# A change to a kernel

A Trainium2 kernel in raw Bass for eight cores. Each change is traced through the code before it is run; then its result is given, and at the end why.

## The inputs

The reference program's inputs, by name, type and shape, before any split over the cores:

~~~text
x: float32 [8, 256, 128]
ctx_1024: float32 [8, 256, 128]
g_xattn: float32 [4]
g_ffn: float32 [4]
L0_xattn_igate_kernel: float32 [384, 4]
L0_xattn_igate_bias: float32 [4]
L0_xattn_fgate_kernel: float32 [384, 4]
L0_xattn_fgate_bias: float32 [4]
L0_xattn_rms_scale: float32 [32]
L0_ffn_router_w: float32 [128, 8]
L0_ffn_w1: float32 [8, 128, 512]
L0_ffn_b1: float32 [8, 512]
L0_ffn_w2: float32 [8, 512, 128]
L0_ffn_b2: float32 [8, 128]
L0_ffn_gamma: float32 [8, 128]
L0_ffn_beta: float32 [8, 128]
L1_xattn_Wq: float32 [128, 128]
L1_xattn_Wk: float32 [128, 128]
L1_xattn_Wv: float32 [128, 128]
L1_ffn_router_w: float32 [32, 128]
L1_ffn_router_bias: float32 [32]
L1_ffn_gate_w: float32 [32, 128, 128]
L1_ffn_up_w: float32 [32, 128, 128]
L1_ffn_down_w: float32 [32, 128, 128]
L1_ffn_sgate_w: float32 [512, 128]
L1_ffn_sup_w: float32 [512, 128]
L1_ffn_sdown_w: float32 [128, 512]
L2_xattn_Wq: float32 [128, 128]
L2_xattn_Wkv: float32 [16, 128]
L2_xattn_Wc: float32 [128, 128]
L2_ffn_q_w: float32 [128, 128]
L2_ffn_q_b: float32 [128]
L2_ffn_k_w: float32 [128, 64]
L2_ffn_k_b: float32 [64]
L2_ffn_v_w: float32 [128, 64]
L2_ffn_v_b: float32 [64]
L2_ffn_o_w: float32 [128, 128]
L2_ffn_o_b: float32 [128]
L2_ffn_router_w: float32 [128, 8]
L2_ffn_router_b: float32 [8]
L2_ffn_w1: float32 [8, 128, 256]
L2_ffn_b1: float32 [8, 256]
L2_ffn_w2: float32 [8, 256, 128]
L2_ffn_b2: float32 [8, 128]
L3_xattn_Wq: float32 [128, 128]
L3_xattn_bq: float32 [128]
L3_xattn_Wk: float32 [128, 128]
L3_xattn_bk: float32 [128]
L3_xattn_Wv: float32 [128, 128]
L3_xattn_bv: float32 [128]
L3_ffn_gate_w: float32 [8, 128]
L3_ffn_lb_bias: float32 [8]
L3_ffn_w1: float32 [8, 128, 128]
L3_ffn_w2: float32 [8, 128, 128]
L3_ffn_cfc: float32 [128, 128]
L3_ffn_cproj: float32 [128, 128]
~~~

## The kernel

This version passes the check below. Parts that the changes do not touch are left out, as marked.

~~~python
from contextlib import ExitStack
import numpy as np
import concourse.bass as bass
from concourse import mybir
F32 = mybir.dt.float32
F16 = mybir.dt.float16
BF16 = mybir.dt.bfloat16
U32 = mybir.dt.uint32
ALU = mybir.AluOpType
ACT = mybir.ActivationFunctionType
X_AXIS = mybir.AxisListType.X
CORES = 8
P = 128
N, D = 256, 128
T = N // P
NHEAD = 16
BLK = 32
HG = P // BLK
GROUPS = NHEAD // HG
# ... lines 20 to 22 left out
SHIFT = 1024.0
W_SCALE = 64.0
# ... lines 25 to 30 left out
class Steps:
    def __init__(self, sem):
        self.sem, self.n = sem, 0
    def inc(self, ins):
        ins.then_inc(self.sem, 1)
        self.n += 1
    def link(self, eng, ins):
        ins.then_inc(self.sem, 1)
        self.n += 1
        eng.wait_ge(self.sem, self.n)
# ... lines 41 to 43 left out
    st = k.dve_steps
# ... lines 45 to 62 left out
def warm_up(nc, k, products, bank=5):
# ... lines 64 to 85 left out
class Loads:
# ... lines 87 to 91 left out
        self.s_hi, self.s_lo = k.sem("piece_hi"), k.sem("piece_lo")
        self.pieces = []
# ... lines 94 to 98 left out
    def whole(self, nc, sp, name, dst, src):
# ... lines 100 to 105 left out
    def make_hi(self, nc, act, p, part=0, parts=1, scale=True):
        _, _, n, at = self.pieces[p]
        if part == 0:
            act.wait_ge(self.s_piece[p % RING], 16 * (p // RING + 1))
        a, b = n * part // parts, n * (part + 1) // parts
        piece = self.k.ring[:, p % RING, a:b]
        ins = nc.scalar.activation(self.k.w_hi[:, at + a:at + b], piece, ACT.Copy, scale=W_SCALE)
        if scale:
            ins = nc.scalar.activation(piece, piece, ACT.Copy, scale=W_SCALE)
        if part == parts - 1:
            ins.then_inc(self.s_hi, 1)
    def make_lo(self, nc, pool, p, part=0, parts=1):
        _, _, n, at = self.pieces[p]
        if part == 0:
            pool.wait_ge(self.s_hi, p + 1)
        a, b = n * part // parts, n * (part + 1) // parts
        ins = nc.gpsimd.tensor_tensor(self.k.w_lo[:, at + a:at + b], self.k.ring[:, p % RING, a:b], self.k.w_hi[:, at + a:at + b],
                                      ALU.subtract)
        if part == parts - 1:
            ins.then_inc(self.s_lo, 1)
    def scale_lo(self, nc, dve, p):
        _, _, n, at = self.pieces[p]
# ... lines 128 to 162 left out
def mlstm(nc, k, prep):
    NH, HD = 4, 32
# ... lines 165 to 190 left out
    def tensor(pe):
# ... lines 192 to 212 left out
        def log_decay(r):
# ... lines 214 to 216 left out
            nc.tensor.matmul(lg[:, N:W3], sel, rows[:, P:N], start=False, stop=True, skip_group_check=True).then_inc(s_lg, 1)
        def weigh(r):
            pe.wait_ge(s_c, r + 1)
            c = cT[r % 2]
            nc.tensor.matmul(out[:, 0, r, :], c[:, 0:P], Vm[:, 0, r, :], start=True, stop=True)
            nc.tensor.matmul(out[:, 1, r, :], c[:, P:N], Vm[:, 0, r, :], start=True, stop=False)
            nc.tensor.matmul(out[:, 1, r, :], c[:, N:W3], Vm[:, 1, r, :], start=False, stop=True).then_inc(s_o, 1)
        def turn(i, src):
            for t in range(T):
                at = NH * (2 * i + t)
                ins = nc.tensor.transpose(cols_psum[:, at:at + NH], src[:, t * P:(t + 1) * P], k.ident[0:NH, 0:NH])
            ins.then_inc(s_tp, 1)
# ... lines 229 to 252 left out
    def scalar(act):
        st = k.act_steps
# ... lines 255 to 258 left out
        nc.scalar.activation(k.ctxT[:, :], k.ps[:, 5, 0:N], ACT.Copy).then_inc(s_ctx, 1)
# ... lines 260 to 263 left out
        nc.scalar.activation(soft, e1, ACT.Ln, bias=1.0).then_inc(s_soft, 1)
        nc.scalar.preload_act_table_set("exp_and_others")
        nc.scalar.activation(k.tanh_g[:, :], k.g_all, ACT.Tanh).then_inc(k.s_tanh, 1)
        L.make_hi(nc, act, 0, scale=False)
        act.wait_ge(s_top, 1)
        nc.scalar.activation(em, m_, ACT.Exp, scale=-1.0).then_inc(s_em, 1)
        L.make_hi(nc, act, 1, scale=False)
        act.wait_ge(s_cols, 1)
        for r in range(NH):
# ... lines 273 to 277 left out
            nc.scalar.activation(dT[r % 2][:, N:W3], lg[:, N:W3], ACT.Exp, bias=aT[:, 1, r:r + 1]).then_inc(s_d, 1)
        nc.scalar.preload_act_table_set("sqrt_and_others")
        L.make_hi(nc, act, 2, scale=False)
        act.wait_ge(s_n, 1)
        nc.scalar.activation(squares, out[:, :, :, 0:HD], ACT.Square).then_inc(s_sq, 1)
        L.make_hi(nc, act, 3, 0, 2, scale=False)
        act.wait_ge(s_ss, 1)
        nc.scalar.activation(ss, ss, ACT.Sqrt).then_inc(s_rs, 1)
        L.make_hi(nc, act, 3, 1, 2, scale=False)
# ... lines 287 to 292 left out
    def vector(dve):
        st = k.dve_steps
# ... lines 295 to 300 left out
        nc.vector.tensor_copy(k.identh[:, :], k.ident).then_inc(k.s_identh, 1)
# ... lines 302 to 307 left out
        nc.vector.scalar_tensor_tensor(e1, f_min, -1.0, f_min, ALU.mult, ALU.min).then_inc(s_abs, 1)
# ... lines 309 to 312 left out
        nc.vector.scalar_tensor_tensor(a_, k.ps[i_row, 6, 0:N], k.gate_b[i_row, 0:1], cs, ALU.add, ALU.subtract).then_inc(s_a, 1)
# ... lines 314 to 317 left out
        nc.vector.tensor_scalar(ntop, top, -1.0, None, ALU.mult).then_inc(s_ntop, 1)
# ... lines 319 to 324 left out
        for r in range(NH):
# ... lines 326 to 329 left out
            nc.vector.scalar_tensor_tensor(cT[r % 2], k.ps[:, r, 0:W3], SCALE, dT[r % 2], ALU.mult, ALU.mult).then_inc(s_c, 1)
        L.scale_lo(nc, dve, 1)
        dve.wait_ge(s_o, NH)
        summed = out[:, :, :, 0:HD]
        at = k.attn[:, :, :].rearrange("p t (h e) -> p t h e", h=NH)
# ... lines 335 to 351 left out
class Feed:
    def __init__(self, nc, k, tag, ln, E, K, kind, router, bias=None, guard=None):
        self.nc, self.k, self.tag, self.ln, self.E, self.K, self.kind = nc, k, tag, ln, E, K, kind
        self.router, self.bias, self.guard = router, bias, guard
        self.s_xh, self.s_xl, self.s_logits, self.s_arg, self.s_exp, self.s_G = k.feed_sems
        self.at = ("l0f", "l1f", "l2f", "l3f").index(tag) + 1
# ... lines 358 to 369 left out
    def turned_scalar(self, act):
        nc, k = self.nc, self.k
        for t in range(T):
            act.wait_ge(k.ln_tp, T * self.ln + t + 1)
            nc.scalar.activation(k.xh[:, t * P:(t + 1) * P], turned(k, self.ln, t), ACT.Copy).then_inc(self.s_xh, 1)
            nc.scalar.activation(k.xnT[:, t * P:(t + 1) * P], turned(k, self.ln, t), ACT.Copy).then_inc(k.ln_T, 1)
        nc.scalar.preload_act_table_set("gelu_and_others" if self.kind == "softmax_top" else "exp_and_others")
    def inputs_vector(self, dve):
        k = self.k
        for t in range(T):
            dve.wait_ge(k.ln_T, T * self.ln + t + 1)
            cols = slice(t * P, (t + 1) * P)
            self.nc.vector.tensor_tensor(k.xl[:, cols], k.xnT[:, cols], k.xh[:, cols], ALU.subtract).then_inc(self.s_xl, 1)
# ... lines 383 to 388 left out
    def exp_scalar(self, act):
# ... lines 390 to 392 left out
        elif self.kind == "sigmoid":
            self.nc.scalar.activation(self.ex, self.raw, ACT.Exp, scale=-1.0).then_inc(self.s_exp, 1)
# ... lines 395 to 398 left out
    def pick_vector(self, dve):
        nc, st, E, K = self.nc, self.k.dve_steps, self.E, self.K
# ... lines 401 to 411 left out
        if self.kind == "softmax_top":
            nc.vector.tensor_tensor(self.one, self.top[:, :, 0], self.top[:, :, 1], ALU.subtract)
            st.link(dve, nc.vector.tensor_tensor(self.ex, logits, self.top[:, :, 0:1].to_broadcast([P, T, E]), ALU.subtract))
            nc.vector.scalar_tensor_tensor(self.ex, self.one.unsqueeze(2).to_broadcast([P, T, E]), 0.5, self.ex,
                                           ALU.mult, ALU.add).then_inc(self.s_arg, 1)
        elif self.kind != "sigmoid":
            nc.vector.tensor_tensor(self.ex, logits, self.top[:, :, 0:1].to_broadcast([P, T, E]), ALU.subtract).then_inc(self.s_arg, 1)
# ... lines 419 to 423 left out
    def weigh_vector(self, dve, midway=None, scale=1.0):
        nc, k, st, E = self.nc, self.k, self.k.dve_steps, self.E
# ... lines 426 to 428 left out
        if self.kind == "softmax_top":
            st.link(dve, nc.vector.scalar_tensor_tensor(pm, ex, 1.0, self.mask, ALU.add, ALU.mult))
            dve.wait_ge(k.s_tanh, 1)
            nc.vector.tensor_scalar(k.G[:, :, 0:E], pm, 0.5, scale, ALU.mult, ALU.mult).then_inc(self.s_G, 1)
            dve.wait_ge(self.s_G, self.at)
# ... lines 434 to 450 left out
        nc.vector.scalar_tensor_tensor(k.G[:, :, 0:E], pm, scale, by_token, ALU.mult, ALU.mult).then_inc(self.s_G, 1)
        dve.wait_ge(self.s_G, self.at)
    def up(self, pe, out, col):
        nc, k = self.nc, self.k
        at = k.up_at[self.tag] + col
# ... lines 456 to 458 left out
def normed_experts(nc, k, ln, prep=(), packs=()):
# ... lines 460 to 471 left out
    s_up, s_act, s_xb, s_R, s_var, s_std, s_rs, s_fw, s_gtp, s_gT, s_beta = [k.sem(f"{tag}_{n}") for n in (
        "up", "hidden", "residual", "summed", "var", "var_eps", "rstd", "gated_rstd", "gates_tp", "gates_T", "beta")]
    s_dn, k.l0f_var = k.l0f_downs, s_var
    bank = lambda e, b: k.ps[:, b, 0:N]
    down = lambda e: k.ps[:, 4 + e % R, 0:N].rearrange("p (t d) -> p t d", t=T)
    def tensor(pe):
# ... lines 478 to 493 left out
        for e in range(E + 1):
# ... lines 495 to 500 left out
            if e == 2:
                pe.wait_ge(f.s_G, f.at)
# ... lines 503 to 512 left out
    def guard(act, e):
        act.wait_ge(s_var, e + 1)
        nc.scalar.activation(frs[e % 2], fmv[e % 2][:, :, 1], ACT.Identity, bias=k.norm_eps).then_inc(s_std, 1)
    def scalar(act):
# ... lines 517 to 521 left out
        for e in range(E):
            if e >= R:
                act.wait_ge(s_dn, e - R + 1)
            for b in range(NF):
                i = e * NF + b
                act.wait_ge(s_up, i + 1)
                nc.scalar.activation(H[e % R][:, b, :], k.ps[:, b, 0:N], ACT.Gelu, bias=b1[:, i:i + 1],
                                     scale=1.0 / W_SCALE).then_inc(s_act, 1)
# ... lines 530 to 533 left out
            if e == 2:
                act.wait_ge(s_gtp, 1)
                nc.scalar.activation(gT, k.ps[0:E, 6, 0:N], ACT.Copy).then_inc(s_gT, 1)
# ... lines 537 to 539 left out
        nc.scalar.activation(frs[1], fmv[1][:, :, 1], ACT.Sqrt, bias=k.norm_eps).then_inc(s_std, 1)
    def pool(pool):
# ... lines 542 to 550 left out
        for e in range(E):
            if e + 2 < E:
                residual(e + 2)
            if e < E - 1:
# ... lines 555 to 557 left out
                if e == 0:
                    pool.wait_ge(f.s_G, f.at)
                nc.gpsimd.tensor_tensor(fw[e % 2], frs[e % 2], k.G[:, :, e:e + 1].rearrange("p t e -> p (t e)"), ALU.mult).then_inc(s_fw, 1)
    def vector(dve):
        st = k.dve_steps
# ... lines 563 to 566 left out
        f.weigh_vector(dve, scale=k.tanh_g[:, 1:2])
        for p in (2, 3):
            L.scale_lo(nc, dve, p)
        def stats(e):
            dve.wait_ge(s_dn, e + 1)
            dve.wait_ge(s_xb, e + 1)
            nc.vector.tensor_tensor(Rs[e % 2], down(e), xb[e % 2], ALU.add).then_inc(s_R, 1)
# ... lines 574 to 601 left out
            if e:
                weighted(e - 1)
    return dict(tensor=tensor, scalar=scalar, gpsimd=pool, vector=vector)
# ... lines 605 to 611 stand in the diff
        self.RAW = self.LAG + 2
        self.s_up, self.s_act, self.s_raw, self.s_dn, self.s_sum, self.s_Gtp, self.s_GT, self.s_b2 = [k.sem(f"{tag}_{n}") for n in (
            "up", "act", "hidden", "down", "added", "gates_tp", "gates_T", "output_bias")]
# ... lines 615 to 619 left out
        self.scale = k.tanh_mix[:, 0:1] if kind == "gelu" else k.tanh_g[:, gi:gi + 1]
# ... lines 621 to 654 left out
    def down(self, pe, u):
        nc, k = self.nc, self.k
        if u == 0:
            pe.wait_ge(k.loads.s[self.tag + "_dn"], 16)
# ... lines 659 to 662 left out
        if u >= 2:
            pe.wait_ge(self.s_sum, u - 1)
# ... lines 665 to 677 left out
        k.loads.need(pe, self.tag, (max(b for _, bs in banks for b in bs) + 1) * P - 1)
# ... lines 679 to 683 left out
        for bank, blocks in banks:
# ... lines 685 to 687 left out
    def turn_gates(self, pe):
        nc, k, f = self.nc, self.k, self.f
        pe.wait_ge(f.s_G, f.at)
# ... lines 691 to 693 left out
    def scalar(self, act):
# ... lines 695 to 697 left out
        for s in self.steps():
            if s < U:
                bank, n = self.banks(s)[0][0], self.cols(s)
                act.wait_ge(self.s_up, per * s + 1)
                if self.kind == "gelu":
                    if s >= self.RAW:
                        act.wait_ge(self.s_dn, s - self.RAW + 1)
                    for i in range(2):
                        b = self.units[s][0] * 2 + i
                        nc.scalar.activation(self.raw[s % self.RAW][:, i * N:(i + 1) * N], k.ps[:, bank, i * N:(i + 1) * N],
                                             ACT.Gelu, bias=self.b1[:, b:b + 1], scale=1.0 / W_SCALE).then_inc(self.s_act, 1)
                else:
                    if s >= 2:
                        act.wait_ge(self.s_raw, s - 1)
                    nc.scalar.activation(self.sg[s % 2][:, 0:n], k.ps[:, bank, 0:n],
                                         ACT.Silu if self.kind == "swiglu" else ACT.Relu, scale=1.0 / W_SCALE).then_inc(self.s_act, 1)
            if self.b2 is not None and s == self.LAG + 1:
                act.wait_ge(self.s_Gtp, 1)
                nc.scalar.activation(k.GTf[0:8, :], k.ps[0:8, 5, 0:N], ACT.Copy).then_inc(self.s_GT, 1)
            for p in [p for at, p in self.make if at == s]:
                k.loads.make_hi(nc, act, p)
# ... lines 719 to 727 stand in the diff
        nc, k, n = self.nc, self.k, self.cols(u)
        dve.wait_ge(self.s_act, u + 1)
        dve.wait_ge(self.s_up, len(self.banks(0)) * (u + 1))
        if u >= self.RAW:
            dve.wait_ge(self.s_dn, u - self.RAW + 1)
        nc.vector.scalar_tensor_tensor(self.raw[u % self.RAW][:, 0:n], k.ps[:, self.banks(u)[-1][0], 0:n], 1.0 / W_SCALE,
                                       self.sg[u % 2][:, 0:n], ALU.mult, ALU.mult).then_inc(self.s_raw, 1)
    def add(self, dve, u):
        nc, k, st = self.nc, self.k, self.k.dve_steps
        dve.wait_ge(self.s_dn, u + 1)
        last = u == len(self.units) - 1
        for n, blocks in enumerate(self.sums(u)):
            g = blocks[0][0] // 2 if self.kind == "gelu" else blocks[0][0] - len(self.shared_experts())
            for t in range(T):
# ... lines 742 to 744 left out
                if last and n == len(self.sums(u)) - 1 and self.done is not None:
                    ins.then_inc(self.done, 1)
# ... lines 747 to 749 left out
            elif n == len(self.sums(u)) - 1:
                ins.then_inc(self.s_sum, 1)
                dve.wait_ge(self.s_sum, u + 1)
# ... lines 753 to 755 left out
        nc, k, f, st, U = self.nc, self.k, self.f, self.k.dve_steps, len(self.units)
# ... lines 757 to 797 left out
        ins = nc.scalar.activation(a.V[:, t, :, 0:a.dv], values_psum(k, a, bank, t), ACT.Copy)
    return ins
class ContextKeys:
    def __init__(self, nc, k, a, part, bank, place=None):
        self.nc, self.k, self.a, self.part, self.bank = nc, k, a, part, bank
        self.place = part if place is None else place
        self.s_p, self.s_hi, self.s_packed = a.key_sems[:3]
        self.groups = [(g, k.ps[:, bank, c:c + N]) for g, c in ((2 * part, 0), (2 * part + 1, N))] if part < 2 else None
    def tensor(self, pe):
        nc, k, a = self.nc, self.k, self.a
        pe.wait_ge(k.loads.s[a.in_sem], 16)
# ... lines 809 to 818 left out
    def scalar(self, act):
        nc, k, a = self.nc, self.k, self.a
        act.wait_ge(self.s_p, self.place + 1)
        if self.groups:
# ... lines 823 to 826 left out
            for g, kk in self.groups:
                hi = k.hi[:, 4 + g % 2, :]
# ... lines 829 to 834 left out
        ins.then_inc(self.s_hi, 1)
    def vector(self, dve):
# ... lines 837 to 839 left out
        dve.wait_ge(self.s_hi, self.place + 1)
        if a.after is not None:
            dve.wait_ge(a.after.s_place, a.PLACED)
        for g, kk in self.groups:
            hi = k.hi[:, 4 + g % 2, :]
# ... lines 845 to 849 left out
class ContextChoice:
    def __init__(self, nc, k, a, biased, banks):
        self.nc, self.k, self.a, self.biased, self.banks = nc, k, a, biased, banks
        self.s_p, self.s_hi = k.sem("choice_projected"), k.sem("choice_hi")
        self.kv = k.ps[:, banks[1], 0:T * 16].rearrange("p (t e) -> p t e", t=T)
    def tensor(self, pe):
        nc, k, a = self.nc, self.k, self.a
        pe.wait_ge(k.loads.s[a.in_sem], 16)
# ... lines 858 to 864 left out
    def scalar(self, act):
# ... lines 866 to 870 left out
        nc.scalar.activation(k.Vc[:, :, 0, :], self.kv[:, :, 8:16], ACT.Copy).then_inc(self.s_hi, 1)
        nc.scalar.activation(k.choice[:, :], k.ps[:, self.banks[0], 0:N], ACT.Copy).then_inc(self.s_hi, 1)
    def vector(self, dve):
        nc, k = self.nc, self.k
        dve.wait_ge(self.s_hi, 1)
        nc.vector.tensor_tensor(self.spread(1), self.keys(), self.spread(0), ALU.subtract)
        nc.vector.tensor_tensor(k.Vc[:, :, 1, :], self.kv[:, :, 8:16], k.Vc[:, :, 0, :], ALU.subtract)
        for a in self.biased:
            dve.wait_ge(k.loads.s[a.in_sem], 16)
            nc.vector.tensor_scalar(a.signed[:, 0:4], a.bias[:, 0:4], a.sign_q, None, ALU.mult)
            nc.vector.tensor_scalar(a.signed[:, 4:8], a.bias[:, 4:8], a.sign_k, k.shift_rows, ALU.mult, ALU.add).then_inc(a.s_sb, 1)
class Attention:
# ... lines 883 to 893 stand in the diff
        self.b_mx = self.b_rd = NHEAD * n
        self.b_st = self.b_ex = self.UNITS * n
        if bias is not None:
            self.s_sb, self.signed = k.sem(f"{tag}_signed_bias"), k.signed[:, 8 * (n % 2):8 * (n % 2) + 8]
        if keys == "ctx":
            self.key_sems = [k.sem(f"{tag}_keys_{n}") for n in ("projected", "hi", "packed", "placed")]
            self.s_place = self.key_sems[3]
        if self.own:
            self.s_v, self.s_vc = [k.sem(f"{tag}_values{x}") for x in ("", "_copied")]
        if self.mqa:
            self.select_sems()
# ... lines 905 to 911 stand in the diff
    def head(self, j):
        return slice(BLK * j, BLK * (j + 1))
    def place_keys(self, nc, sp):
        k = self.k
        sp.wait_ge(k.s_fill, 3)
        for g in range(GROUPS):
            sp.wait_ge(self.key_sems[2], g // 2 + 1)
            for j in range(HG):
# ... lines 920 to 922 left out
    def head_keys(self, g, j):
        return self.K[self.head(j), g, :] if self.own else self.k.KZ[:, 0 if self.mqa else g, j, :]
    def q_psum(self, g):
        return self.k.ps[:, (7, 5, 4, 7)[g], 0:N]
    def k_psum(self, g):
        return self.k.ps[:, (7, 5, 4, 7)[g], N:2 * N]
    def proj(self, pe, g):
        nc, k = self.nc, self.k
        if g == 3:
# ... lines 932 to 941 stand in the diff
        for t in range(T):
            out = k.ps[:, 7, t * P:t * P + nv]
            nc.tensor.matmul(out, k.xnT[:, t * P:(t + 1) * P], self.w["v"][:, 0:nv], start=True, stop=False)
            ins = nc.tensor.matmul(out, k.ones[0:1, :], self.bias_v[0:1, 0:nv], start=False, stop=True)
        ins.then_inc(self.s_v, 1)
    def max_scores(self, pe, g, js):
        nc, k = self.nc, self.k
        pe.wait_ge(self.s_prep, self.b_prep + g + 1)
        if self.keys == "ctx" and g == 0 and js[0] == 0:
            pe.wait_ge(self.s_place, self.PLACED)
        for j in js:
            if 4 * g + j >= 2:
                pe.wait_ge(self.s_rd, self.b_rd + 4 * g + j - 1)
            for t in range(T):
                ins = nc.tensor.matmul(k.ps[:, j % 2, t * N:(t + 1) * N], k.Qs[self.rows(j), g, t * P:(t + 1) * P],
                                       self.head_keys(g, j), start=True, stop=True)
            ins.then_inc(self.s_mx, 1)
    def turn(self, pe, g):
        nc, k = self.nc, self.k
        pe.wait_ge(self.s_nm, self.b_nm + g + 1)
        if g:
            pe.wait_ge(self.s_qa, self.b_qa + g)
        if g == 3:
            pe.wait_ge(self.s_ot, self.b_ot + 1)
        for t in range(T):
            ins = nc.tensor.transpose(self.MT[g][:, t * P:(t + 1) * P], k.NM[:, g % 2, t, :], k.identh[:, :])
        ins.then_inc(self.s_mt, 1)
    def scores_T(self, pe, u):
        nc, k, g, hc = self.nc, self.k, u // 2, u % 2
        if hc == 0:
            pe.wait_ge(self.s_qa, self.b_qa + g + 1)
        if g:
            pe.wait_ge(self.s_ex, self.b_ex + u - 1)
        elif hc == 1:
            pe.wait_ge(self.s_prep, self.b_prep + 3)
        for t in range(T):
            for j in (2 * hc, 2 * hc + 1):
# ... lines 979 to 996 stand in the diff
        for t in range(T):
            ins = nc.tensor.transpose(k.ps[:, 2 + t, g * P:(g + 1) * P], self.OS[g][:, t * P:(t + 1) * P], k.ident)
        if g == GROUPS - 1:
            ins.then_inc(self.s_otp, 1)
    def tensor(self, pe):
        nc, k = self.nc, self.k
        pe.wait_ge(self.k.loads.s[self.in_sem], 16)
# ... lines 1004 to 1013 left out
        self.max_scores(pe, 0, (0, 1))
        if self.keys == "ctx":
            self.proj(pe, 2)
        self.max_scores(pe, 0, (2, 3))
# ... lines 1018 to 1040 stand in the diff
        self.weigh(pe, GROUPS - 1)
        for g in (GROUPS - 2, GROUPS - 1):
            self.turn_out(pe, g)
    def proj_hi(self, act, g):
        nc, k = self.nc, self.k
# ... lines 1046 to 1052 stand in the diff
        if self.own:
            if g >= 2:
# ... lines 1055 to 1060 stand in the diff
            self.proj_hi(act, g)
        nc.scalar.preload_act_table_set("exp_and_others")
        if self.mqa:
            self.choice_scalar(act)
        if self.own:
            act.wait_ge(self.s_v, 1)
            values_copy(nc, k, self, 7).then_inc(self.s_vc, 1)
# ... lines 1068 to 1073 stand in the diff
                act.wait_ge(self.s_pv, self.b_pv + u // 2 - 1)
# ... lines 1075 to 1082 stand in the diff
                self.copy_out(act, u // 2 - 1)
        self.copy_out(act, 2)
        self.copy_out(act, 3)
        nc.scalar.preload_act_table_set("sqrt_and_others")
    def copy_out(self, act, g):
        act.wait_ge(self.s_pv, self.b_pv + g + 1)
        self.nc.scalar.activation(self.OS[g], self.OT[g], ACT.Copy).then_inc(self.s_ot, 1)
    def pack(self, dve, g):
        nc, k = self.nc, self.k
        dve.wait_ge(self.s_hi, self.b_hi + g + 1)
        if self.bias is None:
            ins = nc.vector.scalar_tensor_tensor(k.Qs[:, g, :], k.hi[:, g, :], self.sign_q, self.q_psum(g), ALU.mult, ALU.add)
        else:
            ins = nc.vector.scalar_tensor_tensor(k.Qs[:, g, :], self.q_psum(g), self.bias[:, g:g + 1], k.hi[:, g, :], ALU.add, ALU.add)
        if self.own:
            ins = nc.vector.scalar_tensor_tensor(self.K[:, g, :], self.k_psum(g), self.bias[:, 4 + g:5 + g],
                                                 k.hi[:, 4 + g % 2, :], ALU.add, ALU.add)
        if self.mqa and g == 0:
            for j in range(2, HG):
                ins = nc.vector.tensor_copy(k.KZ[self.head(j), 0, j, :], self.chosen_keys[self.head(j), :])
        ins.then_inc(self.s_prep, 1)
    def maxima(self, dve, g, js):
# ... lines 1105 to 1121 stand in the diff
        if g >= 2:
            dve.wait_ge(self.s_st, self.b_st + 2 * g - 2)
        nc.vector.tensor_tensor(k.Qaug[:, g % 2, :], self.MT[g], k.Qs[:, g, :], ALU.add).then_inc(self.s_qa, 1)
    def vector(self, dve):
        nc, k, st, dv = self.nc, self.k, self.k.dve_steps, self.dv
        if self.mqa:
            self.choice_vector(dve)
        self.pack(dve, 0)
        if self.own:
# ... lines 1131 to 1151 stand in the diff
        if self.done is not None:
            ins.then_inc(self.done, 1)
        else:
            st.link(dve, ins)
    def select_sems(self):
        k, tag = self.k, self.tag
        self.s_score, self.s_oh, self.s_ohtp, self.s_ohT, self.s_sel, self.s_chosen = [
            k.sem(f"{tag}_{x}") for x in ("context_scores", "onehot", "onehot_tp", "onehot_T", "selected", "chosen")]
# ... lines 1160 to 1164 left out
    def score_context(self, pe):
        nc, k = self.nc, self.k
        for t in range(T):
            nc.tensor.matmul(k.ps[:, 2 + t, 0:N], k.xnT[:, t * P:(t + 1) * P], k.choice[:, :], start=True, stop=True).then_inc(self.s_score, 1)
# ... lines 1169 to 1186 left out
    def choice_scalar(self, act):
        nc, k = self.nc, self.k
        act.wait_ge(self.s_ohtp, 1)
        nc.scalar.activation(k.P32[:, 1, 0:N].bitcast(F16), self.ohTp, ACT.Copy).then_inc(self.s_ohT, 1)
# ... lines 1191 to 1194 left out
        nc.scalar.activation(self.V[:, :, 0, 0:8], k.ps[:, 0, 0:T * 8].rearrange("p (t e) -> p t e", t=T),
                             ACT.Copy).then_inc(self.s_chosen, 1)
    def choice_vector(self, dve):
        nc, k, st = self.nc, self.k, self.k.dve_steps
# ... lines 1199 to 1213 left out
def attention_stage(nc, k, a, add, prep=(), pieces=(), after=None):
    def tensor(pe):
        ln_tensor(nc, k, pe, a.ln, prep, after)
        a.tensor(pe)
    def scalar(act):
# ... lines 1219 to 1228 stand in the diff
        k.dve_steps.link(dve, nc.vector.scalar_tensor_tensor(k.x[:, :, :], k.attn[:, :, :], k.tanh_g[:, add:add + 1], k.x[:, :, :],
                                                             ALU.mult, ALU.add))
    return dict(tensor=tensor, scalar=scalar, gpsimd=pool, vector=vector)
def projected_attention_stage(nc, k, a, add, w_out, later, prep=()):
    s_at = a.done
    s_tp, s_T, s_o = [k.sem(f"{a.tag}_{n}") for n in ("attn_tp", "attn_T", "projected")]
# ... lines 1235 to 1247 left out
    def scalar(act):
        ln_scalar(nc, k, act, a.ln, prep)
        a.scalar(act)
        act.wait_ge(s_tp, 1)
        nc.scalar.activation(k.attnT[:, :], k.ps[:, 0, 0:N], ACT.Copy).then_inc(s_T, 1)
# ... lines 1253 to 1258 stand in the diff
        dve.wait_ge(s_o, 1)
        k.dve_steps.link(dve, nc.vector.scalar_tensor_tensor(k.x[:, :, :], k.ps[:, 1, 0:N].rearrange("p (t d) -> p t d", t=T),
                                                             k.tanh_g[:, add:add + 1], k.x[:, :, :], ALU.mult, ALU.add))
    return dict(tensor=tensor, scalar=scalar, gpsimd=pool, vector=vector)
class Latent:
    def __init__(self, nc, k, a, w_out, b_out):
        self.nc, self.k, self.a, self.w_out, self.b_out = nc, k, a, w_out, b_out
        self.s_at = a.done
        self.s_tp, self.s_T, self.s_o, self.s_out = [k.sem(f"{a.tag}_{n}") for n in ("attn_tp", "attn_T", "projected", "tokens_T")]
        self.rows = NHEAD * a.dv
def latent_stage(nc, k, lat, g, prep=()):
# ... lines 1270 to 1282 left out
    def scalar(act):
# ... lines 1284 to 1286 left out
        nc.scalar.activation(k.attnT[0:rows, :], k.ps[0:rows, 0, 0:N], ACT.Copy).then_inc(lat.s_T, 1)
        act.wait_ge(lat.s_o, 1)
        nc.scalar.activation(k.xh[:, :], k.ps[:, 1, 0:N], ACT.Identity, bias=lat.b_out).then_inc(g.f.s_xh, T)
# ... lines 1290 to 1295 stand in the diff
        a.vector(dve)
        g.f.pads_vector(dve)
        dve.wait_ge(lat.s_out, 1)
        nc.vector.tensor_tensor(k.xl[:, :], k.xnT[:, :], k.xh[:, :], ALU.subtract).then_inc(g.f.s_xl, T)
# ... lines 1300 to 1311 left out
    out, at = {}, 0
# ... lines 1313 to 1316 left out
def program(nc, d, out):
    with ExitStack() as ctx:
        k = Ctx()
        k.d = d
        def sb(name, shape, dt=F32):
            return ctx.enter_context(nc.sbuf_tensor(name, shape, dt))
        k.sem = lambda name: ctx.enter_context(nc.semaphore(name))
        k.x, k.xn, k.ctx, k.attn = [sb(n, [P, T, D]) for n in ("x", "xn", "ctx", "attn")]
        k.xnT, k.ctxT, k.attnT = [sb(n, [P, N]) for n in ("xnT", "ctxT", "attnT")]
# ... lines 1326 to 1329 left out
        k.Qs, k.hi = sb("Qs", [P, GROUPS, N], F16), sb("hi", [P, GROUPS + 2, N], F16)
# ... lines 1331 to 1336 left out
        k.identh = sb("identh", [P, P], F16)
# ... lines 1338 to 1344 left out
        k.up_at, k.dn, at = {}, {}, [0, 0]
# ... lines 1346 to 1348 left out
        at = [0, 0]
# ... lines 1350 to 1354 left out
        k.Qaug, k.NM = sb("Qaug", [P, 2, N], F16), sb("NM", [P, 2, T, P], F16)
# ... lines 1356 to 1358 left out
        own_keys = k.PL[:, 2:3, :].rearrange("p a (g n) -> p (a g) n", g=GROUPS)
        k.shift_zeros = k.NM[:, :, :, :].rearrange("p r t n -> p (r t n)")
        k.PH_f32, k.PL_f32 = [b[:, :, :].rearrange("p a b -> p (a b)").bitcast(F32) for b in (k.PH, k.PL)]
        V4 = k.PH_f32[:, 4 * N:8 * N].rearrange("p (t h e) -> p t h e", t=T, h=NHEAD)
        k.signed = sb("signed", [P, 16])
        k.G, k.GTf = sb("G", [P, T, 32]), sb("GTf", [8, N])
        k.misc, k.small, k.idx_i = sb("misc", [P, 480]), sb("small", [P, 128]), sb("idx_i", [P, T * 8], U32)
# ... lines 1366 to 1377 stand in the diff
        k.loads = Loads(nc, k)
        pairs = lambda a, b: [(e, e + 1) for e in range(a, b, 2)]
        l1, l2, l3 = [k.loads.first[t] for t in ("l1f", "l2f", "l3f")]
        att = [Attention(nc, k, 0, "l1x", 2, 8, 8, float(1 / np.sqrt(8.0)), w["l1x"], context_keys, V8, "l1x", "ctx"),
               Attention(nc, k, 1, "l2x", 4, 8, 8, float(1 / np.sqrt(8.0)), w["l2x"], None, V1, "l2x", "chosen", done=k.sem("l2x_attn")),
               Attention(nc, k, 2, "l2m", 5, 4, 4, 0.5, w["l2m"], own_keys, V4, "l2m", "own", bias=w["l2m"]["bias"],
# ... lines 1384 to 1400 stand in the diff
                  attention_stage(nc, k, att[0], 2, [ContextChoice(nc, k, att[1], att[2:], (0, 1))], (4, 5, 6), k.l0f_var),
                  gated_stage(nc, k, 3, gated[0], late[0:1]),
                  projected_attention_stage(nc, k, att[1], 4, w["l2x"]["out"], att[2], late[1:2]),
                  latent_stage(nc, k, latent, gated[1], late[2:3]), attention_stage(nc, k, att[3], 6), gated_stage(nc, k, 7, gated[2])]
        with nc.Block() as block:
# ... lines 1406 to 1425 left out
            def _(pool):
                nc.gpsimd.memset(k.first_rows, 0.0)
                nc.gpsimd.memset(k.ln_eps[:, :], LN_EPS).then_inc(k.s_eps, 1)
                nc.gpsimd.memset(k.PH_f32[:, N:2 * N], 0.0)
                nc.gpsimd.memset(k.shift_zeros.bitcast(F32), 0.0).then_inc(k.s_fill, 1)
# ... lines 1431 to 1436 stand in the diff
                    nc.gpsimd.memset(V[:, :, :, dv + 1:BLK], 0.0)
                Vm = k.P32[:, 2, 0:T * 4 * 33].rearrange("p (t h e) -> p t h e", t=T, h=4)
                nc.gpsimd.memset(Vm[:, :, :, 32:33], 1.0).then_inc(k.s_fill, 1)
                pool.wait_ge(k.s_fill, 2)
                nc.gpsimd.memset(k.Kc[:, :, :].rearrange("p t (j r) -> p (t j) r", r=BLK)[:, :, 0:2], SHIFT)
# ... lines 1442 to 1446 left out
    at = 0
# ... lines 1448 to 1452 left out
def layouts(i):
# ... lines 1454 to 1475 left out
    for n, (kd, lo) in enumerate(((8, 2), (8, 1), (4, 2), (4, 1))):
# ... lines 1477 to 1505 left out
    o["l2m"] = joined(L2M, dict(
        q=blocks(half(i["L2_ffn_q_w"]), 4), k=blocks(i["L2_ffn_k_w"], 4), v=f(i["L2_ffn_v_w"]),
        bias=bias_cols(half(i["L2_ffn_q_b"]), i["L2_ffn_k_b"], 4), bias_v=f(i["L2_ffn_v_b"]).reshape(1, -1), out=f(i["L2_ffn_o_w"]),
        out_b=f(i["L2_ffn_o_b"]).reshape(P, 1), router=f(i["L2_ffn_router_w"]), router_b=spread(i["L2_ffn_router_b"]),
        b1=hidden_cols(i["L2_ffn_b1"]), b2=f(i["L2_ffn_b2"])))
    o["l3x"] = joined(L3X, dict(
        q=blocks(i["L3_xattn_Wq"], 8), k=blocks(i["L3_xattn_Wk"], 8), v=f(i["L3_xattn_Wv"]),
        bias=bias_cols(i["L3_xattn_bq"], i["L3_xattn_bk"], 8), bias_v=f(i["L3_xattn_bv"]).reshape(1, -1),
# ... lines 1514 to 1530 left out
~~~

## The check

Each version is built for the chip and then run in the instruction-level simulator with its race detector on. The run must end, and the outputs must be finite and agree with the reference within bounds. A version can fail by a data race, a semaphore race, a deadlock, NaN or inf, wrong values, a read of memory that it has not written, or a refusal by the build. The simulator fills memory that was never written with NaN and refuses most reads of bytes that still belong to an earlier tile. The race detector takes semaphore waits and drains, with what follows from them, as order. Queue order serves between TensorE's matmuls and transposes, except in the row-tile case below; on another engine it does not order a compute instruction's write after an earlier compute instruction's read, whatever the distance. It also counts as data races, when nothing orders them, two engines on one PSUM bank and 32-partition quadrant, reads included; two matmuls from different row tiles of one tiling mode into one bank and quadrant; and two Pool instructions in which different Q7 cores both read or both write the same 16 partitions, the cores being counted from each operand's start partition. A wait on an engine's compute instruction covers its earlier compute instructions. Most reads of SBUF or PSUM bytes last written under another tensor's name are refused, padding included.

## Change 1, to the kernel above

~~~diff
--- before.py
+++ after.py
@@ -605,7 +605,7 @@
 class Gated:
     LAG = 2
     def __init__(self, nc, k, tag, kind, gi, units, shared, feed, b1=None, b2=None, make=(), ln=None, src=None, done=None):
-        self.done, self.late = done, None
+        self.done = done
         self.nc, self.k, self.tag, self.kind, self.gi, self.f = nc, k, tag, kind, gi, feed
         self.units, self.shared, self.b1, self.b2, self.make, self.ln, self.src = units, shared, b1, b2, make, ln, src
         self.ring = 3 if kind == "swiglu" else 4
@@ -719,9 +719,6 @@
         if self.done is None:
             nc.scalar.preload_act_table_set("sqrt_and_others")
     def pool(self, pool):
-        if self.late is not None:
-            pool.wait_ge(self.f.s_G, self.f.at)
-            self.k.loads.make_lo(self.nc, pool, self.late)
         for _, p in self.make:
             self.k.loads.make_lo(self.nc, pool, p)
     def hidden(self, dve, u):
@@ -883,11 +880,13 @@
     PLACED = 16 * NHEAD
     UNITS = 2 * GROUPS
     def __init__(self, nc, k, n, tag, ln, kd, dv, scale, w, K, V, in_sem, keys, bias=None, bias_v=None, done=None):
-        self.done, self.after, self.split = done, None, None
+        self.done, self.after = done, None
         self.nc, self.k, self.n, self.tag, self.ln, self.kd, self.dv, self.scale = nc, k, n, tag, ln, kd, dv, scale
         self.w, self.K, self.V, self.in_sem, self.keys, self.bias, self.bias_v = w, K, V, in_sem, keys, bias, bias_v
         self.own, self.mqa = keys == "own", keys == "chosen"
         self.sign_q, self.sign_k = [k.signs[:, c:c + 1] for c in ((0, 1) if kd == 8 else (2, 3))]
+        self.summed = () if self.own else (2, 3)
+        self.s_sum = k.sem(f"{tag}_hi_summed_{n}")
         (self.s_pj, self.s_hi, self.s_prep, self.s_mx, self.s_rd, self.s_nm, self.s_mt, self.s_qa, self.s_st, self.s_ex,
          self.s_pv, self.s_ot, self.s_otp) = k.attention_sems
         self.b_pj = self.b_hi = self.b_prep = self.b_nm = self.b_mt = self.b_qa = self.b_pv = self.b_ot = GROUPS * n
@@ -905,7 +904,7 @@
         self.OT = [k.ps[:, 6 + g % 2, 0:N] for g in range(GROUPS)]
         self.OS = [k.PL_f32[:, g * N:(g + 1) * N] for g in range(GROUPS)]
         self.O = k.ps[:, 2:4, :].rearrange("p t (h e) -> p t h e", h=NHEAD)
-        self.MT = [k.ps[:, b, N:N + P].bitcast(F16) for b in (6, 6, 7, 6)]
+        self.MT = [k.ps[:, b, N:N + P].bitcast(F16) for b in ((6, 6, 7, 6) if self.own else (6, 7, 7, 6))]
         self.mx = k.small[:, 0:16].rearrange("p (r t j) -> p r t j", r=2, t=T)
         self.rs = k.small[:, 16:16 + T * NHEAD].rearrange("p (t h) -> p t h", t=T)
         self.attn = k.attn[:, :, 0:NHEAD * dv].rearrange("p t (h e) -> p t h e", h=NHEAD)
@@ -932,10 +931,16 @@
             pe.wait_ge(self.s_prep, self.b_prep + 1)
             if self.own:
                 pe.wait_ge(self.s_vc, 1)
-        ins = nc.tensor.matmul(self.q_psum(g), self.w["q"][:, g * P:(g + 1) * P], k.xnT[:, :], start=True, stop=True)
+        ins = nc.tensor.matmul(self.q_psum(g), self.w["q"][:, g * P:(g + 1) * P], k.xnT[:, :], start=True,
+                               stop=g not in self.summed, skip_group_check=True)
         if self.own:
             ins = nc.tensor.matmul(self.k_psum(g), self.w["k"][:, g * P:(g + 1) * P], k.xnT[:, :], start=True, stop=True)
         ins.then_inc(self.s_pj, 1)
+    def add_hi(self, pe, g):
+        nc, k = self.nc, self.k
+        pe.wait_ge(self.s_hi, self.b_hi + g + 1)
+        ins = nc.tensor.matmul(self.q_psum(g), k.identh[:, :], k.hi[:, g, :], start=False, stop=True, skip_group_check=True)
+        ins.then_inc(self.s_sum, 1)
     def own_values(self, pe):
         nc, k, nv = self.nc, self.k, NHEAD * self.dv
         pe.wait_ge(self.s_prep, self.b_prep + 1)
@@ -979,18 +984,19 @@
                 ins = nc.tensor.matmul(k.ps[:, 2 + j, t * N:(t + 1) * N], self.head_keys(g, j)[:, t * P:(t + 1) * P],
                                        k.Qaug[self.rows(j), g % 2, :], start=True, stop=True)
         ins.then_inc(self.s_st, 1)
-    def weigh(self, pe, g):
+    def weigh(self, pe, g, parts=range(T)):
         nc, k = self.nc, self.k
         pe.wait_ge(self.s_ex, self.b_ex + 2 * g + 2)
-        if g >= 2:
+        if g >= 2 and 0 in parts:
             pe.wait_ge(self.s_ot, self.b_ot + g - 1)
         at = 2 * (g % 2)
         probs = k.P32[:, at:at + 2, :].rearrange("p u (j s q) -> p (u j) s q", j=2, s=T)
-        for s in range(T):
+        for s in parts:
             for j in range(HG):
                 ins = nc.tensor.matmul(self.OT[g][self.head(j), :], self.V[:, s, 0 if self.mqa else HG * g + j, :], probs[:, j, s, :],
                                        start=(s == 0), stop=(s == T - 1))
-        ins.then_inc(self.s_pv, 1)
+        if T - 1 in parts:
+            ins.then_inc(self.s_pv, 1)
     def turn_out(self, pe, g):
         nc, k = self.nc, self.k
         pe.wait_ge(self.s_ot, self.b_ot + g + 1)
@@ -1018,23 +1024,28 @@
         if self.own:
             self.own_values(pe)
         else:
+            self.add_hi(pe, 2)
             self.proj(pe, 3)
         self.max_scores(pe, 1, (0, 1))
-        for u in range(self.UNITS):
-            g, hc = u // 2, u % 2
-            if hc == 0:
-                self.turn(pe, g)
-                if 0 < g < GROUPS - 1:
-                    self.max_scores(pe, g + 1, (2,))
-            self.scores_T(pe, u)
-            if self.own and u == 0:
+        if not self.own:
+            self.add_hi(pe, 3)
+        for g in range(GROUPS):
+            self.turn(pe, g)
+            if g + 1 < GROUPS:
+                self.max_scores(pe, g + 1, (2, 3))
+            self.scores_T(pe, 2 * g)
+            if self.own and g == 0:
                 self.proj(pe, 3)
-            if hc == 0 and g + 1 < GROUPS:
-                self.max_scores(pe, g + 1, (3,) if g else (2, 3))
-            if hc == 1 and g >= 1:
-                self.weigh(pe, g - 1)
-            if hc == 1 and g + 2 < GROUPS:
-                self.max_scores(pe, g + 2, (0, 1))
+            if 0 < g < GROUPS - 1:
+                self.weigh(pe, g - 1, (0,))
+            if g + 2 < GROUPS:
+                self.max_scores(pe, g + 2, (0,))
+            self.scores_T(pe, 2 * g + 1)
+            if g + 2 < GROUPS:
+                self.max_scores(pe, g + 2, (1,))
+            if 0 < g < GROUPS - 1:
+                self.weigh(pe, g - 1, (1,))
+        self.weigh(pe, GROUPS - 2)
         pe.wait_ge(self.s_ex, self.b_ex + self.UNITS - 1)
         for g in range(GROUPS - 2):
             self.turn_out(pe, g)
@@ -1046,7 +1057,9 @@
         act.wait_ge(self.s_pj, self.b_pj + g + 1)
         if self.bias is not None and g == 0:
             act.wait_ge(self.s_sb, 1)
-        if self.bias is None:
+        if self.bias is None and g in self.summed:
+            ins = nc.scalar.activation(k.hi[:, g, :], self.q_psum(g), ACT.Identity, scale=self.sign_q)
+        elif self.bias is None:
             ins = nc.scalar.activation(k.hi[:, g, :], self.q_psum(g), ACT.Copy)
         else:
             ins = nc.scalar.activation(k.hi[:, g, :], self.q_psum(g), ACT.Identity, bias=self.signed[:, g:g + 1], scale=self.sign_q)
@@ -1055,6 +1068,15 @@
                 act.wait_ge(self.s_prep, self.b_prep + g - 1)
             ins = nc.scalar.activation(k.hi[:, 4 + g % 2, :], self.k_psum(g), ACT.Identity, bias=self.signed[:, 4 + g:5 + g], scale=self.sign_k)
         ins.then_inc(self.s_hi, 1)
+    def pack_summed(self, act, g):
+        nc, k = self.nc, self.k
+        act.wait_ge(self.s_sum, self.summed.index(g) + 1)
+        act.wait_ge(self.s_prep, self.b_prep + g)
+        if self.bias is None:
+            ins = nc.scalar.activation(k.Qs[:, g, :], self.q_psum(g), ACT.Copy)
+        else:
+            ins = nc.scalar.activation(k.Qs[:, g, :], self.q_psum(g), ACT.Identity, bias=self.bias[:, g:g + 1])
+        ins.then_inc(self.s_prep, 1)
     def scalar(self, act):
         nc, k = self.nc, self.k
         for g in range(2 if self.keys == "ctx" else 3):
@@ -1068,6 +1090,8 @@
         for g in range(2 if self.keys == "ctx" else 3, GROUPS):
             if not (self.own and g == 3):
                 self.proj_hi(act, g)
+        for g in self.summed:
+            self.pack_summed(act, g)
         for u in range(self.UNITS):
             act.wait_ge(self.s_st, self.b_st + u + 1)
             if u >= 4:
@@ -1075,8 +1099,6 @@
             hc = u % 2
             s = k.ps[:, 2 + 2 * hc:4 + 2 * hc, :].rearrange("p a b -> p (a b)")
             nc.scalar.activation(k.P32[:, u % 4, :], s, ACT.Exp, scale=self.scale).then_inc(self.s_ex, 1)
-            if self.split is not None and u < 4:
-                k.loads.make_hi(nc, act, self.split, u, 4)
             if self.own and u == 1:
                 self.proj_hi(act, 3)
             if u in (3, 5):
@@ -1105,17 +1127,31 @@
         nc, k = self.nc, self.k
         for j in js:
             dve.wait_ge(self.s_mx, self.b_mx + 4 * g + j + 1)
+            if g >= 2 and j == 0:
+                dve.wait_ge(self.s_nm, self.b_nm + g - 1)
             nc.vector.tensor_reduce(self.mx[:, g % 2, :, j], k.ps[:, j % 2, :].rearrange("p (t n) -> p t n", t=T), X_AXIS,
                                     ALU.max).then_inc(self.s_rd, 1)
+    def shift_parts(self, g):
+        nm = self.k.NM[:, g % 2, :, :].rearrange("p t (j r) -> p t j r", r=BLK)
+        return nm[:, :, :, 0], nm[:, :, :, 1], self.mx[:, g % 2, :, :]
+    def shifts_pool(self, pool, g):
+        nc, k = self.nc, self.k
+        hi, lo, mx = self.shift_parts(g)
+        down, whole = k.shift_down[:, :, :], k.shift_whole[:, :, :]
+        pool.wait_ge(self.s_rd, self.b_rd + 4 * g + 4)
+        if g >= 2:
+            pool.wait_ge(self.s_mt, self.b_mt + g - 1)
+        nc.gpsimd.tensor_tensor(hi, mx, down, ALU.mult)
+        k.pool_steps.link(pool, nc.gpsimd.tensor_tensor(whole, mx, down, ALU.mult))
+        nc.gpsimd.tensor_tensor(lo, whole, hi, ALU.subtract).then_inc(self.s_nm, 1)
     def shifts(self, dve, g):
         nc, k, st = self.nc, self.k, self.k.dve_steps
+        hi, lo, mx = self.shift_parts(g)
         dve.wait_ge(self.s_rd, self.b_rd + 4 * g + 4)
-        if g >= 2:
-            dve.wait_ge(self.s_mt, self.b_mt + g - 1)
-        nm = k.NM[:, g % 2, :, :].rearrange("p t (j r) -> p t j r", r=BLK)
-        mx = self.mx[:, g % 2, :, :]
-        st.link(dve, nc.vector.tensor_scalar(nm[:, :, :, 0], mx, -1.0 / SHIFT, None, ALU.mult))
-        nc.vector.scalar_tensor_tensor(nm[:, :, :, 1], mx, -1.0 / SHIFT, nm[:, :, :, 0], ALU.mult, ALU.subtract).then_inc(self.s_nm, 1)
+        dve.wait_ge(self.s_nm, self.b_nm + g)
+        dve.wait_ge(self.s_mt, self.b_mt + g - 1)
+        st.link(dve, nc.vector.tensor_scalar(hi, mx, -1.0 / SHIFT, None, ALU.mult))
+        nc.vector.scalar_tensor_tensor(lo, mx, -1.0 / SHIFT, hi, ALU.mult, ALU.subtract).then_inc(self.s_nm, 1)
     def shift_q(self, dve, g):
         nc, k = self.nc, self.k
         dve.wait_ge(self.s_mt, self.b_mt + g + 1)
@@ -1131,21 +1167,17 @@
             self.maxima(dve, 0, (0, 1))
         self.pack(dve, 1)
         self.maxima(dve, 0, range(2 if self.own else 0, HG))
-        for g in range(GROUPS):
-            self.shifts(dve, g)
-            if g == 0:
+        for g in range(GROUPS - 1):
+            ahead = 1 if self.own and g == 0 else 2
+            if self.own and g == 0:
                 self.pack(dve, 2)
-            elif g + 1 < GROUPS:
-                self.maxima(dve, g + 1, (0,))
+            self.maxima(dve, g + 1, range(ahead))
             self.shift_q(dve, g)
-            if g == 1 and self.own:
+            if self.own and g == 1:
                 self.pack(dve, 3)
-            if g == 0:
-                if not self.own:
-                    self.pack(dve, 3)
-                self.maxima(dve, 1, range(HG))
-            elif g + 1 < GROUPS:
-                self.maxima(dve, g + 1, range(1, HG))
+            self.maxima(dve, g + 1, range(ahead, HG))
+        self.shifts(dve, GROUPS - 1)
+        self.shift_q(dve, GROUPS - 1)
         dve.wait_ge(self.s_otp, self.n + 1)
         st.link(dve, nc.vector.reciprocal(self.rs, self.O[:, :, :, dv]))
         ins = nc.vector.tensor_tensor(self.attn, self.O[:, :, :, 0:dv], self.rs.unsqueeze(3).to_broadcast([P, T, NHEAD, dv]), ALU.mult)
@@ -1219,10 +1251,12 @@
         ln_scalar(nc, k, act, a.ln, prep)
         a.scalar(act)
     def pool(pool):
-        for g in range(GROUPS if pieces else 0):
-            pool.wait_ge(a.s_nm, a.b_nm + g + 1)
-            for i in range(3 * g, 3 * g + 3):
-                k.loads.make_lo(nc, pool, pieces[i // 4], i % 4, 4)
+        for g in range(GROUPS):
+            if g < GROUPS - 1:
+                a.shifts_pool(pool, g)
+            if pieces:
+                for i in range(3 * g, 3 * g + 3):
+                    k.loads.make_lo(nc, pool, pieces[i // 4], i % 4, 4)
     def vector(dve):
         ln_vector(nc, k, dve, a.ln, prep)
         a.vector(dve)
@@ -1253,6 +1287,8 @@
     def pool(pool):
         nc.gpsimd.memset(later.V[:, :, :, later.dv:later.dv + 1], 1.0)
         nc.gpsimd.memset(later.V[:, :, :, later.dv + 1:BLK], 0.0).then_inc(k.s_fill, 1)
+        for g in range(GROUPS - 1):
+            a.shifts_pool(pool, g)
     def vector(dve):
         ln_vector(nc, k, dve, a.ln, prep)
         a.vector(dve)
@@ -1290,6 +1326,8 @@
         nc.scalar.activation(k.xnT[:, :], k.ps[:, 1, 0:N], ACT.Identity, bias=lat.b_out).then_inc(lat.s_out, 1)
         g.scalar(act)
     def pool(pool):
+        for group in range(GROUPS - 1):
+            a.shifts_pool(pool, group)
         g.pool(pool)
     def vector(dve):
         ln_vector(nc, k, dve, a.ln, prep)
@@ -1366,12 +1404,13 @@
         k.cmask = k.Qaug[:, :, :].rearrange("p r n -> p (r n)").bitcast(BF16)[:, 0:N + P]
         k.identb, k.tanh_g, k.mhalf = sb("identb", [P, P], BF16), sb("tanh_g", [P, 8]), sb("minus_half", [P, 8])
         k.norm_eps = k.mhalf[:, 7:8]
+        k.shift_down, k.shift_whole = [sb(n, [P, T, HG]) for n in ("shift_down", "shift_whole")]
         k.ln_eps, k.tanh_mix = sb("ln_eps", [P, 1]), sb("tanh_mix", [P, 1])
         k.ps = ctx.enter_context(nc.psum_tensor("ps", [P, 8, 512], F32))
         k.ln_var, k.ln_std, k.ln_xn, k.ln_tp, k.ln_T = [k.sem("ln_" + n) for n in ("var", "std", "xn", "tp", "T")]
         k.s_fill, k.s_tanh, k.s_eps, k.s_identh = [k.sem(n) for n in ("fill", "tanh", "eps", "identh")]
         k.l0f_downs, k.s_done, k.s_stored = k.sem("l0f_down"), k.sem("x_done"), k.sem("stored")
-        k.dve_steps, k.act_steps = Steps(k.sem("dve_steps")), Steps(k.sem("act_steps"))
+        k.dve_steps, k.act_steps, k.pool_steps = [Steps(k.sem(n)) for n in ("dve_steps", "act_steps", "pool_steps")]
         k.feed_sems = [k.sem("feed_" + n) for n in ("x_hi", "x_lo", "logits", "exp_arg", "exp", "gates")]
         k.attention_sems = [k.sem("att_" + n) for n in ("proj", "proj_hi", "packed", "max_scores", "maxima", "shifts", "turned",
                                                         "q_shifted", "scores_T", "probs", "weighed", "out_copied", "out_turned")]
@@ -1384,17 +1423,16 @@
                          bias_v=w["l2m"]["bias_v"], done=k.sem("l2m_attn")),
                Attention(nc, k, 3, "l3x", 6, 8, 8, float(1 / np.sqrt(128.0)), w["l3x"], context_keys, V8, "l3x", "ctx", bias=w["l3x"]["bias"],
                          bias_v=w["l3x"]["bias_v"])]
-        att[3].after, att[0].split = att[0], 7
+        att[3].after = att[0]
         feed = [Feed(nc, k, "l1f", 3, 32, 4, "softmax_all", w["l1x"]["router"], w["l1x"]["router_b"], (ALU.max, 1e-12)),
                 Feed(nc, k, "l2f", None, 8, 2, "softmax_all", w["l2m"]["router"], w["l2m"]["router_b"], (ALU.add, 1e-8)),
                 Feed(nc, k, "l3f", 7, 8, 2, "sigmoid", w["l3x"]["router"], w["l3x"]["router_b"], (ALU.add, 1e-6))]
         latent = Latent(nc, k, att[2], w["l2m"]["out"], w["l2m"]["out_b"])
         gated = [Gated(nc, k, "l1f", "swiglu", 3, pairs(0, 36), (0, 1), feed[0], ln=3,
-                       make=list(zip((4, 6, 8, 10, 12, 13, 14, 15, 16), range(l1 + 4, len(k.loads.pieces))))),
+                       make=list(zip((2, 4, 6, 8, 10, 12, 13, 14, 15, 16), range(l1 + 3, len(k.loads.pieces))))),
                  Gated(nc, k, "l2f", "gelu", 5, [(e,) for e in range(8)], (), feed[1], b1=w["l2m"]["b1"],
                        b2=w["l2m"]["b2"][0:8, :], src=latent),
                  Gated(nc, k, "l3f", "relu2", 7, [(0,)] + pairs(1, 9), (0,), feed[2], ln=7, done=k.s_done)]
-        gated[0].late = 7
         early = [ContextKeys(nc, k, att[0], part, (1, 2, 0)[part], place) for place, part in enumerate((2, 0, 1))]
         late = [ContextKeys(nc, k, att[3], part, (1, 1, 0)[part]) for part in range(3)]
         stages = [mlstm(nc, k, early[0:2]), normed_experts(nc, k, 1, early[2:], early[1:2]),
@@ -1431,6 +1469,7 @@
                 nc.gpsimd.memset(k.ones[:, :], 1.0)
                 nc.gpsimd.memset(k.mhalf[:, 0:T], -0.5)
                 nc.gpsimd.memset(k.norm_eps, 1e-6)
+                nc.gpsimd.memset(k.shift_down[:, :, :], -1.0 / SHIFT)
                 nc.gpsimd.memset(k.Kc[:, :, :].rearrange("p t n -> p (t n)").bitcast(F32), 0.0)
                 for V, dv in ((V8, 8), (V1, 8)):
                     nc.gpsimd.memset(V[:, :, :, dv:dv + 1], 1.0)
~~~

### Trace

**Step 1. The hunks in order.**
- Gated: `late` and its Pool block (`s_G` wait, `make_lo` of piece 7) go. `make` gains step 2 and piece `l1 + 3`.
- Attention init: `split` goes. `summed` = (2, 3) unless own. A new `s_sum` per object.
- `MT` banks become (6, 7, 7, 6) for non-own, columns 256:384.
- `proj`: stop flag off for g in `summed`. New `add_hi` accumulates `identh` x `hi` into `q_psum(g)` (banks 4 and 7).
- `weigh` is split by s; the PE order is rewritten.
- `proj_hi` is scaled by `sign_q`. New `pack_summed` on ACT writes `Qs` and increments `s_prep`.
- `maxima` gains an `s_nm` wait. `shifts_pool` does g = 0..2 on Pool through `shift_down` and `shift_whole`; DVE keeps `shifts(3)`.
- DVE order is rewritten. Three stages get Pool calls. New SBUF tiles of 8 floats per partition, one new Steps object, one new memset.

**Step 2. Piece 7.** The removed wait belonged only to the removed `make_lo`. ACT makes hi pieces and Pool makes lo pieces in one list, so `s_hi >= p + 1` still matches. The value of `l1` and the PE need of that piece are in left-out lines, so nothing is concluded beyond that.

**Step 3. Accumulation.** Does anything clear the bits between `proj` and `add_hi`? For g=2 the target is bank 4, and between them only `max_scores` writes, in `k.ps[:, j % 2, ...]`, banks 0 and 1. For g=3 the target is bank 7, followed by `max_scores(1, (0, 1))`, again banks 0 and 1. The start=False matmul therefore adds. The Trainium skill's PSUM page allows a synchronised read of a partial sum, and `add_hi` waits `s_hi >= b_hi + g + 1` after ACT's read. Values: hi is fp16(sign·q), the sum is q + hi, and the bias comes after it. Algebraically this is the old Qs.

**Step 4. Pool shifts.** `hi` and `whole` are written from `mx`; the link waits for both, and then `lo` reads them, all in SBUF and on the same partitions. Is `whole` overwritten while `lo(0)` reads it? `shifts_pool(1)` waits `s_rd` 8. DVE reaches that only after `shift_q(0)` waited `s_mt` 1, which follows `turn(0)` and its `s_nm` 1. Ordered. `shift_down` is set before Pool's own wait on `s_fill` 2.

`mx[0]` is rewritten by `maxima(2, j=0)` after `s_nm >= 1`, and `mx[1]` by `maxima(3, 0)` after `s_nm >= 2`. The writers of `s_nm` are Pool for 1..3, then DVE for 4 after `dve.wait_ge(self.s_nm, self.b_nm + g)`, so the increments are ordered.

**Step 5. Liveness, non-own, counts relative to base.** PE: `turn(0)` needs nm 1 from rd 4. `max_scores(1,(2,3))` needs rd 5 and 6, which DVE gives before `shift_q(0)`. `scores_T(0)` needs qa 1. `max_scores(2,0)` needs prep 3 and rd 7. `scores_T(1)` needs prep 3.

For the middle trip, `turn(1)` needs nm 2 (rd 8) and qa 1; `max_scores(2,(2,3))` needs rd 9 and 10; `weigh(0,(0,))` needs ex 2; `max_scores(3,0)` needs prep 4. For the last trip, `turn(3)` needs nm 4 and ot 1, and `weigh(0,(1,))` has already raised pv to 1. Exp 6 needs pv 2, given at the end of trip g=2. No cycle appears.

**Step 6. Liveness, own.** `max_scores(1,3)` needs rd 6, `maxima(1,1)`, after `shift_q(0)`, which needs only `turn(0)`. `pack(3)` needs `s_hi` 4 after exp 1, and `scores_T(1)` is issued before anything needing prep 4. It proceeds.

**Step 7. Split weigh.** Between s=0 and s=1 of `weigh(0)` (bank 6), PE writes banks 0, 1, 4 and 5. For `weigh(1)` in bank 7 it is the same. The bits survive.

**Step 8. The moved reader of bank 7.** `q_psum(3)` is `k.ps[:, 7, 0:N]`. Its final reader was `pack(dve, 3)` before `maxima(1, ...)`; now it is `pack_summed(act, 3)`: `activation(k.Qs[:, g, :], self.q_psum(g), ACT.Copy)`. At the same time `MT[1]` for non-own moved from bank 6 to bank 7. Is `turn(1)`'s write ordered after ACT's read?

`turn(1)` waits `s_nm >= 2` and `s_qa >= 1`. The read's own increment is `s_prep` 4. PE after `add_hi(3)` and before `turn(1)`, beside `turn(0)` with nm 1:
- `max_scores(1, (2, 3))`: prep 2, rd 5 and 6.
- `scores_T(0)`: qa 1.
- `max_scores(2, (0,))`: prep 3, rd 7.
- `scores_T(1)`: prep 3.
- `max_scores(2, (1,))`: prep 3, rd 8.

Prep 3 comes from `pack_summed(2)`, one instruction too early.

Indirect paths: nm 2 comes from Pool after rd 8. Rd 8 comes from DVE, which has waited mx 8 and mt 1 and read `Qs[:, 0]`. Neither needs ACT's second pack. Qa 1 is the same. The first `s_ex` wait on PE is in `scores_T(2)`, after `turn(1)`, and prep 4 is first waited in `max_scores(3, (0,))`, later still. Both bodies are printed in full, so no unseen wait sits between.

The columns differ (0:256 against 256:384), but bank and all four quadrants coincide. The PSUM page makes that a collision, and the check counts it as a data race. The first case is att[0]; att[1] and att[3] repeat it.

**Step 9. Neighbours of the finding.** `scores_T(1)` writes banks 4 and 5; bank 4's ACT reader is `pack_summed(2)`, covered by prep 3. `turn(2)` in bank 7 follows prep 4 and qa 2. In the own case MT[1] stays in bank 6, and `weigh(0)` follows qa 2 through `scores_T(2)`. `shift_q(2)` reads ACT-written Qs through mx after prep 3. The fault begins at `turn(1)`.

**Step 10. Weighing.** Deadlock, value and initialisation suspicions closed where the printed lines reach. A pair remains unordered in every non-own attention: ACT's read of bank 7 in `pack_summed(3)` and PE's transposes in `turn(1)`. A detector that goes by semaphore order should report it in the first attention stage, whatever the actual timing. The forecast is a data race on a PSUM bank.

Verdict before the run: it fails with a data race (chance of passing: 6 in 100).

### Result

The version failed with a data race.

~~~text
PsumBankConflict: PSUM bank conflict (core 0): PE WRITE(ps) and the earlier Activation READ(ps) both use PSUM bank 7, partitions 0-31, and nothing orders them: the earlier instruction is Activation instruction #116 and engine PE is only synchronized with Activation instructions through #115.
Prior Instruction I-2109 : ACT Activation wait:S[att_packed]>=3 out=[dt.float16@Qs_set+768:[[1024, 128], [1, 256]]] in=[dt.float32@ps_set+3584:[[4096, 128], [1, 256]], 0, 1, 0] func=ActivationFunctionType.Copy  update:S[att_packed]++1
Current Instruction I-558 :  PE Matmult wait:S[att_q_shifted]>=1 out=[dt.float16@ps_set+7680:[[8192, 128], [1, 128]]] in=[dt.float16@identh_set:[[128, 128], [1, 128]], dt.float16@NM_set+256:[[512, 128], [1, 128]]] start_tensor_calc=True stop_tensor_calc=True is_transpose=True tile_size=(128, 128) tile_position=(0, 0) 
~~~

## Why change 1 failed

Another version passed the same check. Against the failing version:

~~~diff
--- before.py
+++ after.py
@@ -904,7 +904,7 @@
         self.OT = [k.ps[:, 6 + g % 2, 0:N] for g in range(GROUPS)]
         self.OS = [k.PL_f32[:, g * N:(g + 1) * N] for g in range(GROUPS)]
         self.O = k.ps[:, 2:4, :].rearrange("p t (h e) -> p t h e", h=NHEAD)
-        self.MT = [k.ps[:, b, N:N + P].bitcast(F16) for b in ((6, 6, 7, 6) if self.own else (6, 7, 7, 6))]
+        self.MT = [k.ps[:, b, N:N + P].bitcast(F16) for b in (6, 6, 7, 6)]
         self.mx = k.small[:, 0:16].rearrange("p (r t j) -> p r t j", r=2, t=T)
         self.rs = k.small[:, 16:16 + T * NHEAD].rearrange("p (t h) -> p t h", t=T)
         self.attn = k.attn[:, :, 0:NHEAD * dv].rearrange("p t (h e) -> p t h e", h=NHEAD)
~~~

`turn(1)` on PE transposes into `self.MT[1]`. The edit moved that to bank 7, columns 256:384, for the non-own attentions. `pack_summed(act, 3)` reads `self.q_psum(3)`, bank 7, columns 0:256.

The message matches. `ps_set+3584` is 7 × 512. `ps_set+7680` counts float16, so it is 3840 = 3584 + 256, and `NM_set+256` selects g = 1.

The read waits `S[att_packed]>=3`, and its own increment gives 4. Before `turn(1)`, PE waits `s_prep` only up to 3, in `max_scores(2, (0,))` and `scores_T(1)`; that is likely Activation #115. The waits `s_nm` 2 and `s_qa` 1 come from Pool and DVE work that needs no second pack. `s_prep` 4 is first awaited in `max_scores(3, (0,))`, after `turn(1)`.

The rule is bank × 32-partition quadrant, whatever the columns. The check and the skill's PSUM page state it, and the message names the conflict by bank 7 and partitions 0-31.

The repair restores `(6, 6, 7, 6)`, a cure. Bank 6 has no ACT reader there, `s_qa` 1 orders DVE's read of `MT[0]`, and the next bank 7 write, `turn(2)`, follows `s_prep` 4. The kernel before the change did not depend on the tuple for this: DVE ran `pack(dve, 3)` before `shifts(1)`, so `s_nm` 2 already covered the reads of bank 7.

On a chip, the PSUM page gives an error and wrong data if the two accesses overlap. Nothing excludes that overlap, though how often it happens is not run.

The trace in hindsight. Step 8 decided it, with the right bank, instructions and semaphore counts.

Step 7 is false in "For `weigh(1)` in bank 7 it is the same": between its two parts only `scores_T(5)` writes, banks 4 and 5, since `g + 2 < GROUPS` is false at g = 2. The conclusion stands.

Step 3's "hi is fp16(sign·q)" is false for `att[3]`, where `proj_hi` also adds the signed bias before rounding; the old Qs did the same, so the equality holds. Its "only `max_scores` writes" is not shown for `att[1]`, whose `proj(2)` is not in the printed lines of `tensor`.

Step 8's "Both bodies are printed in full" is false for `tensor`, whose lines 1004 to 1013 are left out; the stretch from `add_hi(3)` to `turn(1)` is printed.

Step 2 left PE's need of the moved piece to unseen lines. The passing version settles for the simulator that this, the accumulation, the Pool shifts and the new order are accepted. The repeats in `att[1]` and `att[3]` are not run.

To carry over. When a PSUM tile moves to another bank while that bank's reader moves to another engine, find the reader's own increment and check that the writing engine waits for at least that count, or for the increment of a later compute instruction or drain of the reader's engine, directly or through another engine's wait, before its first write to the bank in a 32-partition quadrant that the reader reads, even at disjoint columns.
